# A change to a kernel

A Trainium2 kernel in Tile. Each change is traced through the code before it is run; then its result is given, and at the end why.

## The inputs

The reference program's inputs, by name, type and shape:

~~~text
x: float32 [8, 256, 1024]
itok_B_0_23: int32 [8]
itok_B_2_6: int32 [8]
itok_B_4_50: int32 [8]
itok_B_3_7: int32 [8]
L0_cond_W: float32 [1024, 1024]
L0_cond_b: float32 [1024]
L0_cond_lora_As: float32 [32, 1024, 16]
L0_cond_lora_Bs: float32 [32, 16, 1024]
L1_cond_W_gate: float32 [2752, 1024]
L1_cond_W_up: float32 [2752, 1024]
L1_cond_W_down: float32 [1024, 2752]
L1_cond_A_gate: float32 [1, 16, 16, 1024]
L1_cond_B_gate: float32 [1, 16, 2752, 16]
L1_cond_A_up: float32 [1, 16, 16, 1024]
L1_cond_B_up: float32 [1, 16, 2752, 16]
L1_cond_A_down: float32 [1, 16, 16, 2752]
L1_cond_B_down: float32 [1, 16, 1024, 16]
L2_cond_A: float32 [64, 1024, 16]
L2_cond_B: float32 [64, 16, 1024]
L3_cond_A: float32 [8, 1024, 16]
L3_cond_B: float32 [8, 16, 1024]
~~~

## The kernel

This version passes the check below. Parts that the changes do not touch are left out, as marked.

~~~python
from collections import defaultdict, deque
from contextlib import ExitStack
import concourse.bass as bass
import concourse.tile as tile
from concourse import mybir
from concourse._compat import with_exitstack
F32 = mybir.dt.float32
I32 = mybir.dt.int32
AF = mybir.ActivationFunctionType
ALU = mybir.AluOpType
P = 128
D = 1024
NC = D // P
HC = NC // 2
NB = 8
S = 256
R = 16
SLOTS1 = 16
SLOTS2 = 64
TB = 1024
BB = TB // S
NBLK = NB * S // TB
NN = TB // 512
F = 2752
FC = 21
# ... lines 26 to 34 stand in the diff
NBIG = 22
@with_exitstack
def kernel_body(
    ctx: ExitStack,
    tc: tile.TileContext,
    xT: bass.AP,
    tok0: bass.AP,
    tok1: bass.AP,
    tok2: bass.AP,
    tok3: bass.AP,
    w0: bass.AP,
    b0: bass.AP,
    a0: bass.AP,
# ... lines 48 to 53 stand in the diff
    au: bass.AP,
    ad: list,
    bgu: list,
    bd: bass.AP,
    a23: bass.AP,
    a2s: bass.AP,
    bb2: bass.AP,
    bb3: bass.AP,
    outT: bass.AP,
):
    nc = tc.nc
    const = ctx.enter_context(tc.tile_pool(name="const", bufs=1))
    upool = ctx.enter_context(tc.tile_pool(name="u", bufs=NBIG))
    apool = ctx.enter_context(tc.tile_pool(name="a", bufs=3))
    adpool = ctx.enter_context(tc.tile_pool(name="ad", bufs=2))
    bpool = ctx.enter_context(tc.tile_pool(name="b", bufs=1))
    bgpool = ctx.enter_context(tc.tile_pool(name="bg", bufs=2))
    tpool = ctx.enter_context(tc.tile_pool(name="t", bufs=2))
    dram = ctx.enter_context(tc.tile_pool(name="dram", bufs=1, space=bass.MemoryType.DRAM))
    ps_a = ctx.enter_context(tc.tile_pool(name="ps_a", bufs=2, space=bass.MemoryType.PSUM))
    ps_b = ctx.enter_context(tc.tile_pool(name="ps_b", bufs=1, space=bass.MemoryType.PSUM))
    ps_c = ctx.enter_context(tc.tile_pool(name="ps_c", bufs=1, space=bass.MemoryType.PSUM))
    ps_l = ctx.enter_context(tc.tile_pool(name="ps_l", bufs=4, space=bass.MemoryType.PSUM))
    def big(name):
        return upool.tile([P, BIG], F32, tag="u", name=name)
    def bank(pool, name):
        return pool.tile([P, 512], F32, tag=pool.name, name=name)
    ids = const.tile([P, 4, NB], I32, tag="ids", name="ids")
    for j, tok in enumerate((tok0, tok1, tok2, tok3)):
# ... lines 83 to 103 left out
    nc.vector.tensor_scalar(off_a, ids, float(P), part_f, op0=ALU.mult, op1=ALU.add)
    pairs = ids.rearrange("p l (k q) -> p l k q", q=2)
# ... lines 106 to 153 left out
    def gather_a(table, layer, blk, name, pool=apool, tag="a", width=NC * R):
# ... lines 155 to 166 left out
        nc.vector.scalar_tensor_tensor(t, ps, scale, mask, op0=ALU.mult, op1=ALU.mult)
# ... lines 168 to 173 left out
    def shrink(a, src, scale, name):
        ps = bank(ps_l, name)
# ... lines 176 to 180 left out
    def expand(ps, b, i, t, lo, hi, start=False):
# ... lines 182 to 189 left out
    def copy(dst, src, scale=1.0):
        nc.scalar.activation(dst, src, AF.Identity, scale=scale)
    units = []
    pending = []
    beside = deque()
    class Unit:
        def __init__(self, name, emit, share):
            self.name, self.emit, self.share = name, emit, share
            self.ahead = []
            units.append(self)
        def before(self, k, slot, f):
            self.ahead.append((k, slot, f))
        def at(self, slot, f):
            self.ahead.append((0, slot, f))
    def flush():
        while pending:
            pending.pop(0)()
    def weight_sums(engine, a11, a12, a21, a22, s):
        w = a11.shape[-1]
        s2, s3, s4 = (s[:, j * w : (j + 1) * w] for j in range(3))
        engine.tensor_sub(s3, a11, a21)
        engine.tensor_add(a21, a21, a22)
        engine.tensor_sub(s2, a21, a11)
        engine.tensor_sub(s4, a12, s2)
        return {1: a11, 2: a12, 3: s4, 4: a22, 5: a21, 6: s2, 7: s3}
    def token_sums(b11, b12, b21, b22, t1, t2, t3, t4):
        nc.vector.tensor_sub(t3, b22, b12)
        nc.vector.tensor_sub(t1, b12, b11)
# ... lines 218 to 233 stand in the diff
            self.raw, self.sums, self.tok, self.c = {}, {}, {}, {}
            self.units = []
            for s in range(len(ORDER)):
                u = Unit(f"{name}_{s}", lambda at, s=s: self.step(s, at), share[ORDER[s]])
                u.before(2 if nq == 1 else 1, 0, lambda s=s: self.load_tok(s))
                u.before(1, 1, lambda s=s: self.inner_sums(s))
                self.units.append(u)
            first = self.units[0]
            first.before(3, 0, lambda: (self.load("B11"), self.load("B12")))
            first.before(2, 0, lambda: self.load("B22"))
            first.before(1, 0, lambda: self.load("B21"))
            self.units[0].at(2, lambda: self.outer("T3", "B22", "B12", "sub"))
            self.units[1].at(3, lambda: self.outer("B12", "B12", "B11", "sub"))
            self.units[2].at(2, lambda: self.outer("B11", "T3", "B11", "add"))
            self.units[4].at(2, lambda: self.outer("B21", "B21", "B11", "sub"))
        ENDS = {2: (0, 0, "E"), 6: (0, 1, "Z"), 7: (1, 1, "Y"), 4: (1, 0, "X")}
        KEY = {1: "B11", 2: "B21", 3: "B22", 5: "B12", 6: "B11", 7: "T3", 4: "B21"}
        def load(self, key):
            t = big(f"w_{self.name}_{key}")[:, : self.nq * 1024]
            self.raw[key] = t
            self.load_raw(key, t)
        def load_tok(self, s):
            i = ORDER[s]
            self.tok[i] = []
            for kk in range(2):
                t = big(f"tk_{self.name}_{s}_{kk}")[:, : 7 * S]
                nc.sync.dma_start(out=t, in_=toks[self.blk][PLACE[i], kk])
                self.tok[i].append(t)
        def weights(self, i):
            return self.raw[self.KEY[i]].rearrange("p (q s m) -> p q s m", q=self.nq, s=4)
        def outer(self, out, a, b, op):
            if out not in self.raw:
                self.raw[out] = big(f"w_{self.name}_{out}")[:, : self.nq * 1024]
            f = nc.gpsimd.tensor_sub if op == "sub" else nc.gpsimd.tensor_add
            for q in range(self.nq):
                c = slice(q * 1024, (q + 1) * 1024)
                f(self.raw[out][:, c], self.raw[a][:, c], self.raw[b][:, c])
        def inner_sums(self, s):
            i = ORDER[s]
            w = self.weights(i)
            t = big(f"sw_{self.name}_{s}")[:, : self.nq * 1024]
            t = t.rearrange("p (s q m) -> p s q m", s=4, q=self.nq)
            m11, m12, m21, m22 = (w[:, :, j, :] for j in range(4))
            s1, s2, s3, s4 = (t[:, j] for j in range(4))
            nc.gpsimd.tensor_add(s1, m21, m22)
            nc.gpsimd.tensor_sub(s2, s1, m11)
            nc.gpsimd.tensor_sub(s3, m11, m21)
            nc.gpsimd.tensor_sub(s4, m12, s2)
            self.sums[i] = {1: m11, 2: m12, 3: s4, 4: m22, 5: s1, 6: s2, 7: s3}
# ... lines 283 to 304 stand in the diff
                1: ("X", None),
                2: ("E", "X"),
                3: ("Z", None),
                5: ("Y", None),
                6: ("X", "X"),
                7: ("X", "X"),
                4: ("X", "X"),
            }[i]
            if to not in self.c:
                self.result(to)
            out = self.c[to]
            old = self.c[base] if base else None
            def view(c, r, k):
                return c[:, :, r, 1 - k, :]
            def first(r, k, ps):
                if old is None:
                    copy(view(out, r, k), ps)
                else:
                    nc.vector.tensor_add(view(out, r, k), view(old, r, k), ps)
            def more(r, k, ps):
                nc.vector.tensor_add(view(out, r, k), view(out, r, k), ps)
                whole(r, k)
# ... lines 327 to 332 left out
            pa = half(ps_a, "pa")
# ... lines 334 to 336 left out
            pc = half(ps_c, "pc")
# ... lines 338 to 348 left out
            pb = half(ps_b, "pb")
# ... lines 350 to 355 left out
            def last():
                block(pa, 4)
                first(1, 0, pa)
                whole(1, 0)
                if i in self.ENDS:
# ... lines 361 to 366 stand in the diff
    def prepare_tokens(blk, kk, h):
        def add(cost, f):
            beside.append((cost, f))
        t = {}
        def outer():
            for n in ("sa", "sb"):
                t[n] = big(f"{n}_{blk}_{kk}").rearrange("p (i c t) -> p i c t", i=2, c=2)
        flat = [x.rearrange("p i c t -> p i (c t)") for x in h]
        def v(n, i):
            return t[n][:, i].rearrange("p c t -> p (c t)")
        add(0, outer)
        add(1.22, lambda: nc.vector.tensor_add(v("sa", 0), flat[1][:, 0], flat[1][:, 1]))
        add(1.22, lambda: nc.vector.tensor_sub(v("sa", 1), v("sa", 0), flat[0][:, 0]))
        add(1.22, lambda: nc.vector.tensor_sub(v("sb", 0), flat[0][:, 0], flat[1][:, 0]))
        add(1.22, lambda: nc.vector.tensor_sub(v("sb", 1), flat[0][:, 1], v("sa", 1)))
        def inner(n, get, place, count):
            def start():
                b = get().rearrange("p i c (j t) -> p i (c j) t", j=2)
                t[n, "b"] = b
                t[n, "t"] = big(f"tt_{n}_{blk}_{kk}")[:, : count * 1024].rearrange(
                    "p (i s t) -> p i s t", i=count, s=4
# ... lines 388 to 398 left out
            cost = 0.42 if count == 1 else 0.69
            sub, plus = nc.vector.tensor_sub, nc.vector.tensor_add
            b12, b11, b22, b21 = (b_(j) for j in range(4))
            t1, t2, t3, t4 = (t_(j) for j in range(4))
            add(0, start)
            add(cost, lambda: op(sub, 2, b22, b12))
            add(cost, lambda: op(sub, 0, b12, b11))
            add(cost, lambda: op(plus, 1, t3, b11))
            add(cost, lambda: op(sub, 3, b21, t2))
            def store():
                nc.sync.dma_start(
                    out=toks[blk][place : place + count, kk, :, 3 * S :].rearrange("i p t -> p i t"),
                    in_=t[n, "t"].rearrange("p i s t -> p i (s t)"),
                )
            add(0, store)
        inner("h0", lambda: h[0], 0, 2)
        inner("sa", lambda: t["sa"], 2, 2)
        inner("sb", lambda: t["sb"], 4, 2)
        inner("h1", lambda: h[1][:, 1:2], 6, 1)
# ... lines 418 to 426 stand in the diff
        st = sts[blk]
        def load_x():
            st["x"] = xs = [[None] * NN for _ in range(NC)]
            t = {}
            for n in range(NN):
                for h in range(2):
                    t[n, h] = big(f"x_{blk}_{n}_{h}").rearrange("p (c t) -> p c t", c=HC)
                for i, k in enumerate(arrival):
                    xs[k][n] = t[n, k // HC][:, k % HC, :]
# ... lines 436 to 441 left out
        def sum_x(c):
            xs = st["x"]
            t = big(f"xt_{blk}_{c}").rearrange("p (j t) -> p j t", j=4)
            b = xs[c] + xs[c + HC]
            token_sums(*b, *(t[:, j] for j in range(4)))
            st.setdefault("xm", {})[c] = {
                1: b[0], 2: b[2], 3: b[3], 4: t[:, 3], 5: t[:, 0], 6: t[:, 1], 7: t[:, 2]
            }
        def x1(k, n):
            key = "x1", n, k % 2
            if key not in st:
                st[key] = big(f"x1_{blk}_{n}_{k % 2}").rearrange(
                    "p (i c t) -> p i c t", i=2, c=2
                )
            return st[key][:, k // HC, (k // 2) % 2, :]
        def load_w(o):
            t = big(f"w0_{blk}_{o}").rearrange("p (j k) -> p j k", j=2)
            for j in range(2):
                nc.sync.dma_start(out=t[:, j], in_=w0[o + j * HC].rearrange("p c m -> p (c m)"))
            st["w", o] = t
# ... lines 462 to 468 stand in the diff
            nc.vector.scalar_tensor_tensor(
                x1(k, n), ps, bias[:, k : k + 1], st["x"][k][n], op0=ALU.add, op1=ALU.add
            )
        def more(k, n, ps):
            nc.vector.tensor_add(x1(k, n), x1(k, n), ps)
        def finished(kk):
            for n in range(NN):
                nc.sync.dma_start(
                    out=x1d[blk][n, kk], in_=st["x1", n, kk].rearrange("p i c t -> p (i c t)")
                )
            if blk == 0:
                prepare_tokens(blk, kk, [st["x1", n, kk] for n in range(NN)])
        def plain(o, at):
            p, x = o + HC, st["x"]
            pss = {}
            at(0)
            for n in range(NN):
                for j in (o, p):
                    pss[j, n] = bank((ps_a, ps_l)[n], f"pp_{blk}_{j}_{n}")
                for i, c in enumerate(arrival):
# ... lines 489 to 507 left out
        def job(o, at):
            p = o + HC
            w, moving = st["ws", o], [st["xm"][c] for c in range(HC)]
            n = f"0_{blk}_{o}"
            at(0)
            flush()
            pa, pc = bank(ps_a, f"pa_{n}"), bank(ps_c, f"pc_{n}")
            product(pa, w, moving, 1, True)
            with_bias(o, 0, pa)
            at(1)
            product(pc, w, moving, 5, True)
            with_bias(p, 1, pc)
            at(2)
            product(pa, w, moving, 6)
            with_bias(o, 1, pa)
            at(3)
            product(pc, w, moving, 3)
            at(4)
            product(pa, w, moving, 7)
            more(p, 1, pa)
            at(5)
            pb = bank(ps_b, f"pb_{n}")
            product(pb, w, moving, 2, True)
            at(6)
            product(pa, w, moving, 4)
            pl = bank(ps_l, f"pl_{n}")
            b, t = st["b0"], st["t0"]
            expand(pb, b, o, t, 0, 64)
            expand(pc, b, o, t, 64, 128)
            expand(pa, b, p, t, 0, 64)
            expand(pl, b, p, t, 64, 128, start=True)
            more(o, 0, pb)
            more(o, 1, pc)
            with_bias(p, 0, pa)
            more(p, 1, pl)
            at(7)
        for i, o in enumerate((0, 2, 1, 3)):
            if blk == 0 and i == 0:
                u = Unit("0_plain", lambda at, o=o: plain(o, at), 0)
                u.before(1, 0, lambda o=o: load_w(o))
                u.before(1, 0, load_x)
                for c in range(HC):
                    u.before(1, 0, lambda c=c: sum_x(c))
            else:
                u = Unit(f"0_{blk}_{o}", lambda at, o=o: job(o, at), 1.3)
                u.before(1, 0, lambda o=o: load_w(o))
                u.before(1, 3, lambda o=o: sum_w(o))
                if i == 0:
                    u.before(1, 0, load_x)
                    for c in range(HC):
                        u.before(1, 4 + c // 2, lambda c=c: sum_x(c))
# ... lines 559 to 564 stand in the diff
            const.tile([P, 512], F32, tag=f"td{n}", name=f"td_{blk}_{n}") for n in range(NN)
        ]
        def tables(g):
            b = bgpool.tile([P, 2, NN, P], F32, tag="bg", name=f"bgu_{blk}_{g}")
            for table in range(2):
                for n in range(NN):
# ... lines 571 to 577 left out
        def shrink_hidden(g, n, h):
            a, chunks = st["ad", g]
            ps = bank(ps_l, f"pd_{blk}_{g}_{n}")
            for r in range(len(h)):
                shrink_into(ps, r, a, chunks, r, n, h[r], True, True)
            rows, td = slice(0, 32 * len(h)), st["td"][n]
            if g == REST:
                nc.vector.memset(td, 0.0)
            nc.vector.tensor_add(td[rows], td[rows], ps[rows])
        def expand_gu(table, n, g, r, ps, cols=slice(0, P), outs=slice(0, P)):
# ... lines 588 to 596 left out
        def job(g):
            held = {}
            def raw(key, t):
                nc.sync.dma_start(out=t, in_=wgu[g][int(key[1]) - 1, int(key[2]) - 1])
            def done(n, table, c):
                c = c.rearrange("p q i j t -> p (q i) (j t)")
                lo = {}
                def lora():
                    for r in range(4):
                        lo[r] = bank(ps_l, f"pl_{blk}_{g}_{n}_{table}_{r}")
                        expand_gu(table, n, g, r, lo[r])
                last = (n, 1 - table) in held
                other = held.get((n, 1 - table))
                held[n, table] = c
                def each(f, *get):
                    for r in range(4):
                        beside.append((0.69, lambda r=r: f(*(x(r) for x in get))))
                def at(t):
                    return lambda r: t[:, r]
                def bank_of(r):
                    return lo[r]
                add_, mul = nc.vector.tensor_add, nc.vector.tensor_mul
                beside.append((0, lora))
                if table == 1:
                    each(add_, bank_of if last else at(c), at(c), bank_of)
                else:
                    for r in range(4):
                        beside.append((0.69, lambda r=r: add_(c[:, r], c[:, r], lo[r])))
                        beside.append(
                            (0, lambda r=r: nc.scalar.activation(lo[r], c[:, r], AF.Sigmoid))
                        )
                    each(mul, bank_of if last else at(c), at(c), bank_of)
# ... lines 629 to 642 stand in the diff
            held = {}
            def raw(key, t):
                kh, table = int(key[1]) - 1, int(key[2]) - 1
                if table == 0:
                    nc.sync.dma_start(out=t, in_=wrem[kh, 0])
                    return
                nc.sync.dma_start(out=t[:, :512], in_=wrem[kh, 1, :, :512])
                w = t[:, 512:].rearrange("p (c m) -> p c m", m=P)
                for j in range(2):
                    a = st["agu"][j].rearrange("p b (r c) -> p c (b r)", c=NC)
                    nc.scalar.copy(
                        w[:, :, j * BB * R : (j + 1) * BB * R], a[:, kh * HC : (kh + 1) * HC, :]
                    )
            def done(n, table, c):
                c = c.rearrange("p q i j t -> p (q i) (j t)")
                held[n, table] = c
                if (n, 1 - table) not in held:
                    return
                g, u = held[n, 0], held[n, 1]
# ... lines 662 to 666 left out
                def spread(j):
                    src = slice(64 * j + 32 * n, 64 * j + 32 * n + 32)
                    ps = bank(ps_l, f"pt_{blk}_{n}_{j}")
# ... lines 670 to 674 left out
                def lora():
# ... lines 676 to 679 left out
                    for j in range(2):
                        half = slice(FR * j, FR * j + FR)
# ... lines 682 to 686 left out
                left = slice(0, FR)
# ... lines 688 to 690 left out
                def multiply(to, x, y):
                    beside.append((0.69, lambda: nc.vector.tensor_mul(to(), x(), y())))
                beside.append((0, lora))
                beside.append((0.69, lambda: nc.vector.tensor_add(g[:, 0], g[:, 0], lo[0])))
                beside.append((0.69, lambda: nc.vector.tensor_add(u[:, 0], u[:, 0], lo[1])))
                beside.append((0.69, lambda: nc.vector.tensor_add(g[:, 1], g[:, 1], lo[2])))
                beside.append((0, gates))
                for a, b, c in ((g[:, 0], 0, slice(0, P)), (g[left, 1], 2, left)):
                    multiply(lambda b=b, c=c: lo[b][c], lambda a=a: a, lambda b=b, c=c: lo[b][c])
                multiply(lambda: hr[:, 0, n], lambda: u[:, 0], lambda: lo[0])
                multiply(lambda: hr[left, 1, n], lambda: u[left, 1], lambda: lo[2][left])
                beside.append((1.2, hidden))
            q = Quads(blk, f"1_{blk}_r", 1, raw, done, SHARE_REST)
            def shrink_tables():
                st["agu"] = [
                    gather_a(t, 1, blk, f"agu_{blk}_{j}") for j, t in enumerate((ag, au))
                ]
            q.units[0].ahead.insert(0, (3, 0, shrink_tables))
            q.units[0].before(2, 0, lambda: tables(REST))
        rest()
        for g in range(REST):
# ... lines 712 to 734 stand in the diff
                t = big(f"ht_{blk}_{g}").rearrange("p (j t) -> p j t", j=4)
# ... lines 736 to 744 stand in the diff
                for j in range(2)
# ... lines 746 to 752 stand in the diff
                }
                for k in range(2)
            ]
        def rank_rows():
            for n in range(NN):
                rows = slice(64 + 32 * n, 96 + 32 * n)
                t = big(f"rr_{blk}_{n}").rearrange("p (r t) -> p r t", r=4)[rows]
                for r in range(4):
                    copy(t[:, r], st["td"][n][32 * r : 32 * r + 32], 0.5)
                nc.vector.tensor_add(t[:, 0:2], t[:, 0:2], t[:, 2:4])
                nc.vector.tensor_add(t[:, 0], t[:, 0], t[:, 1])
                nc.vector.tensor_mul(st["hr"][rows, 1, n], t[:, 0], mask[rows])
        def load_w(o, g):
            t = big(f"wd_{blk}_{g}_{o}")
# ... lines 767 to 773 stand in the diff
                gather(wr, bd, off_d[:, blk : blk + 1])
                nc.sync.dma_start(out=wr[:FR], in_=wrest)
# ... lines 776 to 791 stand in the diff
            pa, pc = bank(ps_a, f"pa_{n}"), bank(ps_c, f"pc_{n}")
            product(pa, w, moving, 1, True)
            more(o, 0, pa)
            at(1)
            product(pc, w, moving, 5, True)
            more(p, 1, pc)
            at(2)
            flush()
            at(3)
            product(pa, w, moving, 6)
            more(o, 1, pa)
            at(4)
            product(pc, w, moving, 3)
            more(o, 1, pc)
            at(5)
            pb = bank(ps_b, f"pb_{n}")
            product(pb, w, moving, 2, True)
            more(o, 0, pb)
            at(6)
            product(pa, w, moving, 7)
            more(p, 1, pa)
            at(7)
            def last():
                product(pa, w, moving, 4)
                more(p, 0, pa)
            pending.append(last)
        def tables23():
# ... lines 819 to 823 left out
            ps = bank(ps_l, f"pba_{blk}")
            for c in range(NC):
                for n in range(NN):
                    both = slice(2 * n * R, 2 * (n + 1) * R)
# ... lines 828 to 834 left out
            ba = st["ba"] = const.tile([P, P], F32, tag="ba", name=f"ba_{blk}")
# ... lines 836 to 842 left out
        def shrink23(chunks):
            if chunks[0] == 0:
                st["p23"] = bank(ps_l, f"p23_{blk}")
            for c in chunks:
                for r in range(4):
                    shrink_into(
                        st["p23"],
                        r,
                        (st["b2"], st["b3"])[r % 2],
                        NC,
                        c,
                        r // 2,
                        st["x2"][c][r // 2],
                        c == 0,
                        c == NC - 1,
                    )
        def last_layers():
            flush()
            x2 = st["x2"]
            shrink23([HC - 1, NC - 1])
            ps = st["p23"]
            t = rank_out(ps, 1.0, f"t2_{blk}")
            nc.tensor.matmul(ps, st["ba"], t, start=False, stop=True, skip_group_check=True)
            t = rank_out(ps, 1.0, f"t23_{blk}")
            for o in range(NC):
                pss = [bank(ps_l, f"p23_{blk}_{o}_{n}") for n in range(NN)]
                for n in range(NN):
                    expand(pss[n], st["a23"], o, t, 64 * n, 64 * n + 64, start=True)
                for n in range(NN):
                    nc.vector.tensor_add(x2[o][n], x2[o][n], pss[n])
                    at = blk * TB + n * 512
                    nc.scalar.dma_start(
                        out=outT[o * P : (o + 1) * P, at : at + 512], in_=x2[o][n]
                    )
        def next_tokens(kk):
            h = []
            for n in range(NN):
                t = big(f"xn_{blk}_{n}_{kk}")
# ... lines 881 to 904 stand in the diff
    for blk in range(NBLK):
        gate_up(blk)
        down_projection(blk)
    hooks = defaultdict(list)
    for i, u in enumerate(units):
        for k, slot, f in u.ahead:
            hooks[(i - k, slot) if i >= k else (-1, 0)].append(f)
    for f in hooks[-1, 0]:
        f()
    for i, u in enumerate(units):
        def at(slot):
            for f in hooks.pop((i, slot), ()):
                f()
            spent = 0
            while beside and spent < u.share:
                cost, f = beside.popleft()
                f()
                spent += cost
        u.emit(at)
        for slot in sorted(s for j, s in list(hooks) if j == i):
# ... lines 925 to 939 left out
def kernel(**inputs):
# ... lines 941 to 947 left out
    bg, bu = (g[f"L1_cond_B_{k}"][0].transpose(0, 2, 1) for k in ("gate", "up"))
    gate, up = g["L1_cond_W_gate"].T, g["L1_cond_W_up"].T
    down = g["L1_cond_W_down"].T
    a_down = g["L1_cond_A_down"][0].transpose(0, 2, 1)
    def expand_gu(f0, f1):
        t = np.stack([x[:, :, f0:f1] for x in (bg, bu)])
        t = np.pad(t, ((0, 0), (0, 0), (0, 0), (0, 4 * P - (f1 - f0))))
        return np.ascontiguousarray(t.reshape(-1, P))
    def quads(tables, q):
        w = np.stack(tables).reshape(2, 2, 2, 2, P, q, 2, P)
        w = w.transpose(1, 0, 4, 5, 6, 2, 3, 7)
        return np.ascontiguousarray(w.reshape(2, 2, P, -1))
    def shrink_down(lo, hi):
        a = a_down[:, lo:hi]
        return _shrink(np, np.pad(a, ((0, 0), (0, -(hi - lo) % P), (0, 0))))
    def pairs(f0, f1):
        w = _weight(np, down[f0 * P : f1 * P])
        w = np.stack([w[:HC], w[HC:]], 1)
        w = w.transpose(0, 2, 1, 3, 4)
# ... lines 967 to 972 stand in the diff
        "xT": np.ascontiguousarray(g["x"].reshape(NB * S, D).T),
        "tok0": g["itok_B_0_23"],
        "tok1": g["itok_B_2_6"],
        "tok2": g["itok_B_4_50"],
        "tok3": g["itok_B_3_7"],
        "w0": _weight(np, g["L0_cond_W"].T),
        "b0": np.ascontiguousarray(g["L0_cond_b"].reshape(NC, P).T),
        "a0": _shrink(np, g["L0_cond_lora_As"]),
        "bb0": expands(g["L0_cond_lora_Bs"]),
        "wgu": [
# ... lines 983 to 989 stand in the diff
        "ad": [shrink_down(lo, hi) for lo, hi in _groups()],
        "bgu": [expand_gu(lo, hi) for lo, hi in _groups()],
        "bd": expands(g["L1_cond_B_down"][0].transpose(0, 2, 1)),
        "a23": np.concatenate([expands(g[f"L{i}_cond_A"].transpose(0, 2, 1)) for i in (2, 3)]),
        "a2s": _shrink(np, g["L2_cond_A"]),
        "bb2": _shrink(np, g["L2_cond_B"].transpose(0, 2, 1)),
        "bb3": _shrink(np, g["L3_cond_B"].transpose(0, 2, 1)),
# ... lines 997 to 999 left out
    def declare(name, a):
        sent[name] = np.ascontiguousarray(a)
        return nc.dram_tensor(
            name, a.shape, mybir.dt.from_np(a.dtype), kind="ExternalInput"
        ).ap()
    for name, a in arrays.items():
        if isinstance(a, list):
            args[name] = [declare(f"in_{name}_{i}_dram", part) for i, part in enumerate(a)]
# ... lines 1008 to 1015 left out
~~~

## The check

Each version is built for the chip and then run in the instruction-level simulator with its race detector on. The run must end, and the outputs must be finite and agree with the reference within bounds. A version can fail by a data race, a semaphore race, a deadlock, NaN or inf, wrong values, a read of memory that it has not written, or a refusal by the build. The simulator fills memory that was never written with NaN and refuses most reads of bytes that still belong to an earlier tile. Tile gives a tile its slot at its first write; tiles of one tag take their slots in the order in which the code first writes them, while other ready work may be reordered; a deadlock over slots is found when the kernel is built. The race detector takes semaphore waits and drains, with what follows from them, as order. Queue order serves between TensorE's matmuls and transposes, except in the row-tile case below; on another engine it does not order a compute instruction's write after an earlier compute instruction's read, whatever the distance. It also counts as data races, when nothing orders them, two engines on one PSUM bank and 32-partition quadrant, reads included; two matmuls from different row tiles of one tiling mode into one bank and quadrant; and two Pool instructions in which different Q7 cores both read or both write the same 16 partitions, the cores being counted from each operand's start partition. A wait on an engine's compute instruction covers its earlier compute instructions. Most reads of SBUF or PSUM bytes last written under another tensor's name are refused, padding included.

## Change 1, to the kernel above

~~~diff
--- before.py
+++ after.py
@@ -26,9 +26,12 @@
 FR = F - FC * P
 GROUPS = ((0, 4), (4, 8), (8, 12), (12, 16), (16, 20), (20, 21))
 REST = len(GROUPS) - 1
+KQ = 4
 PLACE = {1: 0, 2: 1, 5: 2, 6: 3, 7: 4, 3: 5, 4: 6}
 SLOT = {1: 0, 3: 1, 2: 2, 5: 3, 6: 4, 7: 5, 4: 6}
 ORDER = (1, 2, 3, 5, 6, 7, 4)
+HPLACE = {1: 0, 2: 1, 3: 2, 5: 3, 6: 4, 7: 5, 4: 6}
+WPLACE = {5: 0, 6: 1, 7: 2, 3: 3}
 SHARE = {1: 1.1, 2: 0.8, 3: 1.1, 5: 0.7, 6: 0.3, 7: 0.3, 4: 0.8}
 SHARE_REST = {1: 0.5, 2: 0.3, 3: 0.5, 5: 0.3, 6: 0.2, 7: 0.2, 4: 0.3}
 BIG = 2048
@@ -48,6 +51,7 @@
     bb0: bass.AP,
     wgu: list,
     wrem: bass.AP,
+    wd2: bass.AP,
     wd: list,
     wrest: bass.AP,
     ag: bass.AP,
@@ -218,16 +222,17 @@
         nc.vector.tensor_add(t2, t3, b11)
         nc.vector.tensor_sub(t4, b21, t2)
     def product(ps, w, moving, j, start=False):
-        for k, m in enumerate(moving):
+        for k, (v, m) in enumerate(zip(w, moving)):
             nc.tensor.matmul(
                 ps,
-                w[j][:, k * P : (k + 1) * P],
+                v[j],
                 m[j],
                 start=start and k == 0,
                 stop=k == len(moving) - 1,
                 skip_group_check=True,
             )
     class Quads:
+        deep = 2
         def __init__(self, blk, name, nq, load_raw, done, share):
             self.blk, self.name, self.nq = blk, name, nq
             self.load_raw, self.done = load_raw, done
@@ -283,22 +288,28 @@
         def result(self, key):
             t = big(f"c_{self.name}_{key}")[:, : self.nq * 1024]
             self.c[key] = t.rearrange("p (q i j t) -> p q i j t", q=self.nq, i=2, j=2)
+        def operands(self, i):
+            w, tok = self.sums.pop(i), self.tok.pop(i)
+            return (
+                lambda j, q, kk: w[j][:, q, kk * P : (kk + 1) * P],
+                lambda j, kk: tok[kk][:, SLOT[j] * S : (SLOT[j] + 1) * S],
+            )
         def step(self, s, at):
             i, nq = ORDER[s], self.nq
             n = f"{self.name}_{s}"
-            w, tok = self.sums.pop(i), self.tok.pop(i)
+            w, tok = self.operands(i)
             def half(pool, name):
                 t = pool.tile([P, 512], F32, tag=pool.name, name=f"{name}_{n}")
                 return t[:, : nq * S].rearrange("p (q t) -> p q t", q=nq)
             def block(ps, j, start=False):
                 for q in range(nq):
-                    for kk in range(2):
+                    for kk in range(self.deep):
                         nc.tensor.matmul(
                             ps[:, q, :],
-                            w[j][:, q, kk * P : (kk + 1) * P],
-                            tok[kk][:, SLOT[j] * S : (SLOT[j] + 1) * S],
+                            w(j, q, kk),
+                            tok(j, kk),
                             start=start and q == 0 and kk == 0,
-                            stop=kk == 1,
+                            stop=kk == self.deep - 1,
                             skip_group_check=True,
                         )
             to, base = {
@@ -361,6 +372,84 @@
                     n, table, key = self.ENDS[i]
                     self.done(n, table, self.c.pop(key))
             pending.append(last)
+    class Down(Quads):
+        deep = KQ
+        LIE = {1: (0, 0), 5: (0, 1), 6: (1, 0), 3: (1, 1), 2: (2, 0), 7: (2, 1)}
+        def __init__(self, blk, name, done):
+            self.blk, self.name, self.nq, self.done = blk, name, 2, done
+            self.c, self.w, self.h, self.both, self.ps = {}, {}, {}, {}, {}
+            self.units = []
+            for s in range(len(ORDER)):
+                u = Unit(f"{name}_{s}", lambda at, s=s: self.step(s, at), 0.7)
+                u.before(2, 5, lambda s=s: self.load_first(s))
+                u.before(1, 0, lambda s=s: self.load_second(s))
+                u.before(1, 1, lambda s=s: self.sum_weights(s))
+                for k, slot in enumerate((3, 4, 5, 6)):
+                    u.before(1, slot, lambda s=s, k=k: self.sum_tokens(s, k))
+                self.units.append(u)
+        def source(self, i, k):
+            c = slice(k * 1024, (k + 1) * 1024)
+            if i in WPLACE:
+                return wsum[WPLACE[i], :, c]
+            return wd2[{1: 0, 2: 1, 4: 3}[i], :, c]
+        def tiles(self, kind, s, count):
+            return [
+                big(f"{kind}{j}_{self.name}_{s}").rearrange("p (a c) -> p a c", a=2)
+                for j in range(count)
+            ]
+        def load_first(self, s):
+            i = ORDER[s]
+            w, h = self.tiles("dw", s, 2), self.tiles("dh", s, 2)
+            self.w[s], self.h[s] = w, h
+            tok = hk[self.blk][HPLACE[i]]
+            nc.sync.dma_start(out=w[0][:, 0], in_=self.source(i, 0))
+            nc.sync.dma_start(out=w[0][:, 1], in_=self.source(i, 2))
+            nc.sync.dma_start(out=h[0], in_=tok[:, 0:2])
+            nc.sync.dma_start(out=h[1][:, 1], in_=tok[:, 3])
+        def load_second(self, s):
+            i = ORDER[s]
+            self.w[s] += self.tiles("dx", s, 1)
+            self.h[s] += self.tiles("dk", s, 1)
+            both = self.both[s] = self.tiles("db", s, 1)[0]
+            nc.sync.dma_start(out=both[:, 1], in_=self.source(i, 3))
+            nc.sync.dma_start(out=self.w[s][2][:, 0], in_=self.source(i, 1))
+            nc.sync.dma_start(out=self.h[s][2][:, 0], in_=hk[self.blk][HPLACE[i]][:, 2])
+        def sum_weights(self, s):
+            w = self.w[s]
+            a11, a21, a12, a22 = w[0][:, 0], w[0][:, 1], w[2][:, 0], self.both[s][:, 1]
+            s2, s4, s3 = w[1][:, 0], w[1][:, 1], w[2][:, 1]
+            nc.gpsimd.tensor_sub(s3, a11, a21)
+            nc.gpsimd.tensor_add(a21, a21, a22)
+            nc.gpsimd.tensor_sub(s2, a21, a11)
+            nc.gpsimd.tensor_sub(s4, a12, s2)
+        def sum_tokens(self, s, k):
+            h, both = self.h[s], self.both[s]
+            c = slice(k // 2 * 512, k // 2 * 512 + 512)
+            b11, b12, b21, b22 = h[0][:, 0, c], h[0][:, 1, c], h[2][:, 0, c], h[1][:, 1, c]
+            if k % 2 == 0:
+                t1 = self.ps[s] = bank(ps_l, f"pt_{self.name}_{s}_{k}")
+                copy(t1, b12)
+                nc.vector.tensor_sub(h[2][:, 1, c], b22, t1)
+                nc.vector.tensor_sub(t1, t1, b11)
+                copy(b12, t1)
+            else:
+                t1, t2 = self.ps[s], bank(ps_l, f"pu_{self.name}_{s}_{k}")
+                nc.vector.tensor_sub(t2, b22, t1)
+                copy(h[1][:, 0, c], t2)
+                nc.vector.tensor_sub(both[:, 0, c], b21, t2)
+        def operands(self, i):
+            s = ORDER.index(i)
+            w, h, both = self.w.pop(s), self.h.pop(s), self.both.pop(s)
+            def place(tiles, j, a):
+                if j == 4:
+                    return both[:, a]
+                t, b = self.LIE[j]
+                return tiles[t][:, b]
+            def weights(j, q, kk):
+                return place(w, j, 1).rearrange("p (k q m) -> p k q m", k=KQ, q=2)[:, kk, q]
+            def tokens(j, kk):
+                return place(h, j, 0).rearrange("p (k t) -> p k t", k=KQ)[:, kk]
+            return weights, tokens
     toks = [
         dram.tile([7, 2, P, 7 * S], F32, tag=f"toks{b}", name=f"toks{b}") for b in range(NBLK)
     ]
@@ -418,9 +507,22 @@
     x1d = [
         dram.tile([NN, 2, P, BIG], F32, tag=f"x1d{b}", name=f"x1d{b}") for b in range(NBLK)
     ]
-    hd = [
-        dram.tile([len(GROUPS), NN, P, BIG], F32, tag=f"hd{b}", name=f"hd{b}") for b in range(NBLK)
+    hd = [dram.tile([NN, P, BIG], F32, tag=f"hd{b}", name=f"hd{b}") for b in range(NBLK)]
+    hk = [
+        dram.tile([7, P, 4, KQ * S], F32, tag=f"hk{b}", name=f"hk{b}") for b in range(NBLK)
     ]
+    wsum = dram.tile([4, P, 2 * BIG], F32, tag="wsum", name="wsum")
+    def sum_down(c):
+        t = big(f"wo_{c}").rearrange("p (j c) -> p j c", j=4)
+        cols = slice(c * 512, (c + 1) * 512)
+        nc.gpsimd.dma_start(out=t, in_=wd2[:, :, cols].rearrange("j p c -> p j c"))
+        a11, a12, a21, a22 = (t[:, j] for j in range(4))
+        nc.gpsimd.tensor_add(a22, a21, a22)
+        nc.gpsimd.tensor_sub(a21, a11, a21)
+        nc.gpsimd.tensor_sub(a11, a22, a11)
+        nc.gpsimd.tensor_sub(a12, a12, a11)
+        for j, x in enumerate((a22, a11, a21, a12)):
+            nc.gpsimd.dma_start(out=wsum[j, :, cols], in_=x)
     sts = [{} for _ in range(NBLK)]
     arrival = [c + h for c in range(HC) for h in (0, HC)]
     def layer0(blk):
@@ -462,7 +564,10 @@
         def sum_w(o):
             t = st["w", o]
             a = [t[:, j, h * 512 : (h + 1) * 512] for j in (0, 1) for h in (0, 1)]
-            st["ws", o] = weight_sums(nc.vector, *a, big(f"sw0_{blk}_{o}"))
+            w = weight_sums(nc.vector, *a, big(f"sw0_{blk}_{o}"))
+            st["ws", o] = [
+                {j: x[:, c * P : (c + 1) * P] for j, x in w.items()} for c in range(HC)
+            ]
         def first_shrink():
             st["t0"] = shrink(st["a0"], st["x"], 2.0, f"t0_{blk}")
         def with_bias(k, n, ps):
@@ -559,6 +664,9 @@
                     u.at(4, first_shrink)
             if i % 2:
                 u.at(8, lambda kk=o % 2: finished(kk))
+            if blk or i:
+                for c in ((), (0,), (1,), (2,), (3,), (4,), (5,), (6, 7))[blk * HC + i]:
+                    u.at(1, lambda c=c: sum_down(c))
     def gate_up(blk):
         st = sts[blk]
         st["td"] = [
@@ -629,14 +737,56 @@
                 if last:
                     u = c if table == 1 else other
                     each(mul, at(u), at(other), bank_of)
+                    def send(place, t, kh):
+                        nc.sync.dma_start(
+                            out=hk[blk][place, :, :, g * S : (g + 1) * S],
+                            in_=t[:, 2 * kh : 2 * kh + 2].rearrange("p r (j t) -> p (r j) t", j=2),
+                        )
                     def store():
-                        nc.sync.dma_start(
-                            out=hd[blk][g, n], in_=u.rearrange("p r t -> p (r t)")
-                        )
+                        if g == KQ:
+                            nc.sync.dma_start(
+                                out=hd[blk][n], in_=u.rearrange("p r t -> p (r t)")
+                            )
+                            return
+                        held["h", n] = u
+                        for kh in (0, 1) if n == 0 else (1,):
+                            send(n + kh, u, kh)
                     beside.append((2.0, store))
                     beside.append(
                         (0.7, lambda: shrink_hidden(g, n, [u[:, r] for r in range(4)]))
                     )
+                    if g == KQ or n == 0:
+                        return
+                    for _ in range(2):
+                        beside.append((9, lambda: None))
+                    ps = {}
+                    def half(kq):
+                        b11, b12 = held["h", 0][:, kq], u[:, kq]
+                        b21, b22 = held["h", 0][:, 2 + kq], u[:, 2 + kq]
+                        def one():
+                            t1 = ps[kq] = bank(ps_l, f"po_{blk}_{g}_{kq}")
+                            copy(t1, b12)
+                            nc.vector.tensor_sub(b12, b22, t1)
+                        def two():
+                            nc.vector.tensor_sub(ps[kq], ps[kq], b11)
+                        def three():
+                            t2 = bank(ps_l, f"pv_{blk}_{g}_{kq}")
+                            nc.vector.tensor_sub(t2, b22, ps[kq])
+                            copy(b22, ps[kq])
+                            copy(b11, t2)
+                            ps[kq] = t2
+                        def four():
+                            nc.vector.tensor_sub(b21, b21, ps[kq])
+                        for f in (one, two, three, four):
+                            beside.append((0.69, f))
+                    def send_sums():
+                        send(HPLACE[7], u, 0)
+                        send(HPLACE[5], u, 1)
+                        send(HPLACE[6], held["h", 0], 0)
+                        send(HPLACE[4], held["h", 0], 1)
+                    half(0)
+                    half(1)
+                    beside.append((0, send_sums))
             q = Quads(blk, f"1_{blk}_{g}", 2, raw, done, SHARE)
             q.units[0].before(3, 0, lambda: tables(g))
         def rest():
@@ -712,23 +862,30 @@
             job(g)
     def down_projection(blk):
         st = sts[blk]
-        def load_x2():
-            st["x2"] = [[None] * NN for _ in range(NC)]
+        st["x2"] = [[None] * NN for _ in range(NC)]
+        x2 = st["x2"]
+        def done(mh, n, c):
+            c = c.rearrange("p q i j t -> p (q i) (j t)")
+            x1 = big(f"x2_{blk}_{mh}_{n}").rearrange("p (c i t) -> p i c t", c=2, i=2)
+            for kk in range(2):
+                nc.sync.dma_start(
+                    out=x1[:, kk],
+                    in_=x1d[blk][n, kk, :, mh * 1024 : (mh + 1) * 1024].rearrange(
+                        "p (c t) -> p c t", c=2
+                    ),
+                )
+            for k in range(HC):
+                x2[mh * HC + k][n] = c[:, k]
+                beside.append(
+                    (0.69, lambda k=k: nc.vector.tensor_add(c[:, k], c[:, k], x1[:, k % 2, k // 2]))
+                )
+        Down(blk, f"d_{blk}", done)
+        def load_h():
+            st["h"] = []
             for n in range(NN):
-                for kk in range(2):
-                    t = big(f"x2_{blk}_{n}_{kk}")
-                    nc.sync.dma_start(out=t, in_=x1d[blk][n, kk])
-                    t = t.rearrange("p (i c t) -> p i c t", i=2, c=2)
-                    for k in range(kk, NC, 2):
-                        st["x2"][k][n] = t[:, k // HC, (k // 2) % 2, :]
-        def load_h(g):
-            if g == REST:
-                return
-            st["h", g] = []
-            for n in range(NN):
-                t = big(f"h_{blk}_{g}_{n}")
-                nc.sync.dma_start(out=t, in_=hd[blk][g, n])
-                st["h", g].append(t.rearrange("p (r t) -> p r t", r=4))
+                t = big(f"h_{blk}_{n}")
+                nc.sync.dma_start(out=t, in_=hd[blk][n])
+                st["h"].append(t.rearrange("p (r t) -> p r t", r=4))
         def sum_h(g):
             if g == REST:
                 h = st["hr"]
@@ -736,9 +893,9 @@
                 b = [h[:, c, n] for c in (0, 1) for n in (0, 1)]
                 t1, t2, t3, t4 = (t[:, j] for j in range(4))
                 token_sums(*b, t1, t2, t3, t4)
-                st["hm", g] = [{1: b[0], 2: b[2], 3: b[3], 4: t4, 5: t1, 6: t2, 7: t3}]
+                st["hm"].append({1: b[0], 2: b[2], 3: b[3], 4: t4, 5: t1, 6: t2, 7: t3})
                 return
-            h = st["h", g]
+            h = st["h"]
             b = [h[n][:, 2 * i : 2 * i + 2, :] for i in (0, 1) for n in (0, 1)]
             ta, tb = (
                 big(f"ht_{blk}_{g}_{j}").rearrange("p (j c t) -> p j c t", j=2, c=2)
@@ -746,7 +903,7 @@
             )
             t1, t2, t3, t4 = ta[:, 0], tb[:, 0], ta[:, 1], tb[:, 1]
             token_sums(*b, t1, t2, t3, t4)
-            st["hm", g] = [
+            st["hm"] = [
                 {
                     1: b[0][:, k], 2: b[2][:, k], 3: b[3][:, k],
                     4: t4[:, k], 5: t1[:, k], 6: t2[:, k], 7: t3[:, k],
@@ -767,7 +924,7 @@
             k = 1 if g == REST else 2
             nc.sync.dma_start(
                 out=t[:, : (2 if g == REST else 4) * k * P],
-                in_=wd[g][o].rearrange("p c m -> p (c m)"),
+                in_=wd[g - KQ][o].rearrange("p c m -> p (c m)"),
             )
             if g == REST and o == 0:
                 wr = st["wr"] = big(f"wr_{blk}")[:, :D]
@@ -776,16 +933,20 @@
             st["w", o, g] = t
         def sum_w(o, g):
             t, p = st["w", o, g], o + HC
+            k = 1 if g == REST else 2
             if g == REST:
                 wr = st["wr"]
                 a = t[:, :P], wr[:, o * P : (o + 1) * P], t[:, P : 2 * P], wr[:, p * P : (p + 1) * P]
             else:
                 a = [t[:, j * 2 * P : (j + 1) * 2 * P] for j in range(4)]
-            st["ws", o, g] = weight_sums(nc.gpsimd, *a, t[:, 1024:])
-        def job(o, g, at):
-            p, x2 = o + HC, st["x2"]
-            w, moving = st["ws", o, g], st["hm", g]
-            n = f"2_{blk}_{g}_{o}"
+            w = weight_sums(nc.gpsimd, *a, t[:, 1024:])
+            st.setdefault(("ws", o), []).extend(
+                {j: x[:, c * P : (c + 1) * P] for j, x in w.items()} for c in range(k)
+            )
+        def job(o, at):
+            p = o + HC
+            w, moving = st["ws", o], st["hm"]
+            n = f"2_{blk}_{o}"
             def more(k, j, ps):
                 nc.vector.tensor_add(x2[k][j], x2[k][j], ps)
             at(0)
@@ -881,24 +1042,21 @@
                 nc.sync.dma_start(out=t, in_=x1d[blk + 1][n, kk])
                 h.append(t.rearrange("p (i c t) -> p i c t", i=2, c=2))
             prepare_tokens(blk + 1, kk, h)
-        for g in range(len(GROUPS)):
-            for o in range(HC):
-                u = Unit(f"2_{blk}_{g}_{o}", lambda at, o=o, g=g: job(o, g, at), 0.4)
+        for o in range(HC):
+            u = Unit(f"2_{blk}_{o}", lambda at, o=o: job(o, at), 0.6)
+            for g in (KQ, REST):
                 u.before(2, 0, lambda o=o, g=g: load_w(o, g))
                 u.before(1, 3, lambda o=o, g=g: sum_w(o, g))
-                if blk + 1 < NBLK and g in (1, 3) and o == 1:
-                    u.at(0, lambda g=g: next_tokens(g // 2))
-                if o == 0:
-                    u.before(3, 0, lambda g=g: load_h(g))
-                    if g == 0:
-                        u.before(1, 0, load_x2)
-                    if g == REST:
-                        u.before(3, 4, rank_rows)
-                    u.before(1, 4, lambda g=g: sum_h(g))
-                    if g == REST:
-                        u.before(4, 5, tables23)
-                elif g == REST:
-                    u.at(5, lambda o=o: shrink23([o - 1, o - 1 + HC]))
+            if o == 0:
+                u.before(3, 4, rank_rows)
+                u.before(2, 0, load_h)
+                u.before(1, 2, lambda: sum_h(KQ))
+                u.before(1, 5, lambda: sum_h(REST))
+                u.before(2, 5, tables23)
+            else:
+                u.at(5, lambda o=o: shrink23([o - 1, o - 1 + HC]))
+            if blk + 1 < NBLK and o < 2:
+                u.at(0, lambda o=o: next_tokens(o))
         units[-1].at(9, last_layers)
     for blk in range(NBLK):
         layer0(blk)
@@ -967,6 +1125,8 @@
         return np.ascontiguousarray(w.reshape(HC, P, -1, P))
     whole = FC * P
     last = slice(whole - P, whole)
+    down2 = down[: KQ * 4 * P].reshape(KQ, 2, 2, P, 2, 2, 2, P)
+    down2 = down2.transpose(4, 1, 3, 6, 2, 0, 5, 7)
     g_rest = np.concatenate([gate[:, last], gate[:, whole:], up[:, whole:]], 1)
     u_rest = np.concatenate([up[:, last], np.zeros((D, P), up.dtype)], 1)
     arrays = {
@@ -983,7 +1143,8 @@
             quads([gate[:, f0 * P : f1 * P], up[:, f0 * P : f1 * P]], 2) for f0, f1 in GROUPS[:-1]
         ],
         "wrem": quads([g_rest, u_rest], 1),
-        "wd": [pairs(f0, f1) for f0, f1 in GROUPS],
+        "wd2": np.ascontiguousarray(down2.reshape(4, P, -1)),
+        "wd": [pairs(f0, f1) for f0, f1 in GROUPS[KQ:]],
         "wrest": np.ascontiguousarray(down[whole:]),
         "ag": _shrink(np, g["L1_cond_A_gate"][0].transpose(0, 2, 1)),
         "au": _shrink(np, g["L1_cond_A_up"][0].transpose(0, 2, 1)),
~~~

### Trace

1. The hunks, in order.
- Constants KQ=4, HPLACE, WPLACE. A new input `wd2`.
- `product` now takes a list of per-chunk dicts.
- `Quads` gains `deep` and `operands`.
- New class `Down`: seven "u" tiles per step, PSUM from `ps_l`, reads of `wd2`, `wsum`, `hk`.
- DRAM: `hd` shrinks, `hk` and `wsum` are new. `sum_down(c)` fills `wsum` from hooks in the layer-0 units.
- `gate_up`: `store` sends to `hk`, and `half(0/1)` plus `send_sums` go into `beside` behind two 9-cost fillers.
- `down_projection`: seven Down units, then only four units `2_{blk}_{o}` at share 0.6. `x2` becomes the c tiles, and `next_tokens` is hooked to o=0 and o=1.
- Host: `wd2` layout, and `wd` cut to groups 4 and REST.

2. `wsum` coverage. The list indexed by `blk * HC + i` is (), 0, 1, 2, 3, 4, 5, (6,7), so c=0..7 are each done once, 512 columns each, 4096 = 2*BIG. All lie in layer 0, before any `load_first`. `for j, x in enumerate((a22, a11, a21, a12))` holds s1, s2, s3, s4. WPLACE gives 5:0, 6:1, 7:2, 3:3, which agrees. The in-place sequence a22=a21+a22, a21=a11-a21, a11=a22-a11, a12=a12-a11 gives the same sums as `weight_sums`. The Pool operands start at partition 0 throughout, so each Q7 core keeps its own 16 partitions. Closed.

3. Operand places in Down. j=1 is h[0][0], 5 is h[0][1], 6 is h[1][0], 3 is h[1][1], 2 is h[2][0], 7 is h[2][1], and 4 is `both[:, 0]`. `sum_tokens` for k=0: t1=b12, h[2][1]=b22-b12 (t3), t1=b12-b11 copied to h[0][1] (t1). For k=1: t2=b22-t1 equals t3+b11, copied to h[1][0], and b21-t2 goes to `both[:, 0]`. k=2,3 repeat this on columns 512..1023. Every place is written before `operands`. Each DVE subtract has at most one PSUM input, and the PSUM writes are fp32, as the Trainium skill's PSUM page requires. The weights match in the same way: `both[:, 1]` is a22. Closed.

4. Is `hk` written before it is read? Step 0 of Down is read two units ahead at slot 5, in unit 5 of group 4. The last group that writes `hk` is group 3, and its `done(1,0)` is queued when its last pending piece is flushed in group 4. The cost there is 12 items of 0.69, store 2.0, shrink 0.7, 9, 9, and 8 items of 0.69. At share 1.1 or 0.8 two 0.69 items go per slot: 6 slots, then 1, then 2 for shrink and fillers, then 4, so about 13 slots. The number of slots in `step` is partly left out, but five units of them lie before the read. `send_sums` then precedes it. Closed on a count of three or more slots a unit.

5. Slots of tag "u", 22. At D5 (Down unit 5) slot 0 the live tiles taken in the down phase are 7 for step 5, 7 for step 6, 1 of step 4, c tiles 4, wd 2, `wr` 1: 22, then `load_h` asks for 2 more. Is that a cycle? The release of the step-4 and step-5 tiles needs only matmuls into existing PSUM and c tiles, with no later "u" tile, and that work may move ahead. The printed lines show no cycle. The final units are also crowded, but h, ht and wd are released by matmuls, which themselves take no new "u" tile.

6. Now `beside` in the four new units, which replace 24. `if blk + 1 < NBLK and o < 2: u.at(0, lambda o=o: next_tokens(o))`; NBLK = 8*256/1024 = 2, so this runs for blk=0. `next_tokens(0)` is called at slot 0 of O0 and `next_tokens(1)` at slot 0 of O1. Each ends in `prepare_tokens(blk + 1, kk, h)`, which only appends to `beside`. Question: are these queues emptied before `toks[1]` is read?

7. The reader. Units are created by `gate_up(blk)` then `down_projection(blk)`, so the unit after O3 is the first of block 1's `rest`, R0. It has nq=1, so `u.before(2 if nq == 1 else 1, 0, lambda s=s: self.load_tok(s))` places `load_tok(0)` at slot 0 of O2. It reads `toks[self.blk][PLACE[i], kk]` for kk=0 and 1 with i=1, hence `toks[1][0, 0]` and `toks[1][0, 1]`, all 7*S columns.

8. The writer. Columns `3 * S :` of places 0 and 1 come from the `store` of `inner("h0", ..., 0, 2)`. Its queue position per kk is four outer items of 1.22, four of 0.69, then the store. For kk=1 these stand behind all of kk=0: 4 items at 1.22, 12 at 0.69, 4 at 0.42.

9. The drain. `while beside and spent < u.share` with share 0.6: an item of 0.69 or 1.22 ends the slot, so one such item goes per slot, and two of 0.42. `job(o, at)` calls at(0) to at(7), 8 slots. kk=0 needs 4+12+2 = 18 slots, and kk=1 needs 8 more before its h0 store: 26 slots after O0 slot 0, before counting the x2 adds that `done` also queues. O0 and O1 offer 16. The hooks of a slot run ahead of its drain, so O2 slot 0 reads first. At that point kk=0 has had its h0 store (after 8 slots), and kk=1 has had nothing.

10. Could an earlier write cover those bytes? `toks` has a separate tag per block, and the block-0 call in `finished` is guarded by `if blk == 0` and writes `toks[0]`. The former code queued kk=1 in group 3, nine units before the same read, with about 72 slots. Lines 925 onwards are left out, but the visible part after `u.emit(at)` only visits remaining slots above 7, and O0 and O1 have no such hooks. Tile derives dependencies from the order of the trace, so a read traced before its producer does not wait for it; the later store waits for the read instead. R1, read at O3 slot 0 (place 1), meets the same gap.

11. Weighing. Steps 2 to 4 close. Step 5 leaves slot pressure without a demonstrated cycle, so a build deadlock remains only a lesser possibility. Steps 6 to 10 give a certain fault on every schedule: the load of `toks[1][0, 1]` takes DRAM columns 3*S and up that nothing has written. The forecast is that the simulator meets this as a read of unwritten memory, before NaN could reach an output.

Verdict before the run: it reads memory that it has not written, or goes out of bounds (chance of passing: 5 in 100).

### Result

The version deadlocked.

~~~text
DeadlockException: Deadlock detected!
Tile td_1_0_163 (needed by I-5333, InstMemset from kernel.py::693) is waiting for a slot of tag 'td0' of pool 'const' (bufs=1); all of that tag's slots are held by td_0_0_161.
Tile td_1_1_164 (needed by I-5427, InstMemset from kernel.py::693) is waiting for a slot of tag 'td1' of pool 'const' (bufs=1); all of that tag's slots are held by td_0_1_162.
Tile ba_1_8534 (needed by I-8535, InstMemset from kernel.py::997) is waiting for a slot of tag 'ba' of pool 'const' (bufs=1); all of that tag's slots are held by ba_0_4474.
Tile bgu_0_1_1548 (needed by I-1551, InstDMACopy from kernel.py::152) is waiting for a slot of tag 'bg' of pool 'bg' (bufs=2); all of that tag's slots are held by bgu_0_0_1117, bgu_0_5_805.
Tile ad_0_1_1561 (needed by I-1564, InstDMACopy from kernel.py::152) is waiting for a slot of tag 'ad' of pool 'ad' (bufs=2); all of that tag's slots are held by ad_0_0_1130, ad_0_5_818.
Tile a23_0_4414 (needed by I-4417, InstDMACopy from kernel.py::152) is waiting for a slot of tag 'b' of pool 'b' (bufs=1); all of that tag's slots are held by b0_1_488.
Tile bb3_0_4431 (needed by I-4434, InstDMACopy from kernel.py::152) is waiting for a slot of tag 'a' of pool 'a' (bufs=3); all of that tag's slots are held by agu_0_0_693, agu_0_1_706, bb2_0_4418.
Tile x1_1_1_0_612 (needed by I-613, InstTensorScalarPtr from kernel.py::574) is waiting for a slot of tag 'u' of pool 'u' (bufs=22); all of that tag's slots are held by sa_0_1_584, sb_0_1_585, sw0_0_1_328, sw0_0_2_293, sw0_0_3_404, sw0_1_0_527, w0_0_1_298, w0_0_2_225, w0_0_3_362, w0_1_0_452, w0_1_2_581, x1_0_0_1_375, x1_0_1_1_393, x1_1_0_0_594, x_1_0_0_455, x_1_0_1_456, x_1_1_0_465, x_1_1_1_466, xt_1_0_536, xt_1_1_541, xt_1_2_551, xt_1_3_556.
If the tiles on a line above must be live at the same time, raise bufs= for their tag or give some of them another tag.
  line 1172, in kernel: with tile.TileContext(nc) as tc:
~~~

## Trying a fix

The last line shows w0_0_1, w0_0_2, w0_0_3 and sw0_0_1, sw0_0_2, sw0_0_3 among the 22 holders of 'u', although no xt_0 tile remains. `layer0` stores lists under `st["ws", o]`. In `down_projection`, `st.setdefault(("ws", o), []).extend(` finds them in the same `st`, so `zip` gives `job` the layer-0 weights. They must survive until block 0's down jobs, starving x1_1_1_0; the other lines follow from the stall. That `setdefault` set it off. A repair must separate the lists; a new down key does so without touching layer 0. Steps 6 to 10 found another printed fault, late `next_tokens`; its queue also delays `done(1, 0)`'s x2 adds past `shrink23`. Hooks six and five units before units 0 and 1 land in Down units 1 and 3, before both readers.

~~~diff
--- before.py
+++ after.py
@@ -941,10 +941,10 @@
                 a = [t[:, j * 2 * P : (j + 1) * 2 * P] for j in range(4)]
             w = weight_sums(nc.gpsimd, *a, t[:, 1024:])
-            st.setdefault(("ws", o), []).extend(
+            st.setdefault(("wsd", o), []).extend(
                 {j: x[:, c * P : (c + 1) * P] for j, x in w.items()} for c in range(k)
             )
         def job(o, at):
             p = o + HC
-            w, moving = st["ws", o], st["hm"]
+            w, moving = st["wsd", o], st["hm"]
             n = f"2_{blk}_{o}"
             def more(k, j, ps):
@@ -1057,5 +1057,5 @@
                 u.at(5, lambda o=o: shrink23([o - 1, o - 1 + HC]))
             if blk + 1 < NBLK and o < 2:
-                u.at(0, lambda o=o: next_tokens(o))
+                u.before(6 - o, 0, lambda o=o: next_tokens(o))
         units[-1].at(9, last_layers)
     for blk in range(NBLK):
~~~

Layer-0 weights now end with layer 0, freeing six tiles in block 0, and each down product pairs its three weight chunks with three moving chunks. Some 35 slots drain the backlog and both token halves, well before the reads. The new risk is five to seven token tiles beside the Down tiles in a tag of 22; step tiles once allocated need no further 'u' tile but a new c tile in steps 0 to 3, and no cycle appears. Left-out lines and untested Down arithmetic keep the forecast moderate. Chance of passing: 62 in 100.

The patched version gave wrong values.

~~~text
output 0 (8, 256, 1024): relative error 9.124e-01 (under 2e-2 is asked for); farthest at (2, 128, 444): 19.086851119995117 for -22.304155349731445
~~~

### A second try, on top of the first

The build and run now finish, so the slot fault is gone; a numeric fault it hid now shows. `step` writes through `c[:, :, r, 1 - k, :]`: column half k=0 lands in position 1. `toks` suits this, since `b12, b11, b22, b21 = (b_(j) for j in range(4))` calls position 0 the second column. `hk` stores `p (r j) t` in natural order, and `load_first` puts j=0 in h[0][:, 0], used as b11. Each Down result therefore has its 256-token halves exchanged, mixing batches 2 and 3 among others, while x1 and the last four units stay unexchanged. The new loads set it off. A repair must load b12, b11, b22, b21 from positions 0 to 3. Loading is the better place, because left-out `whole` shares the result layout.

~~~diff
--- before.py
+++ after.py
@@ -405,6 +405,7 @@
             nc.sync.dma_start(out=w[0][:, 0], in_=self.source(i, 0))
             nc.sync.dma_start(out=w[0][:, 1], in_=self.source(i, 2))
-            nc.sync.dma_start(out=h[0], in_=tok[:, 0:2])
-            nc.sync.dma_start(out=h[1][:, 1], in_=tok[:, 3])
+            nc.sync.dma_start(out=h[0][:, 0], in_=tok[:, 1])
+            nc.sync.dma_start(out=h[0][:, 1], in_=tok[:, 0])
+            nc.sync.dma_start(out=h[1][:, 1], in_=tok[:, 2])
         def load_second(self, s):
             i = ORDER[s]
@@ -414,5 +415,5 @@
             nc.sync.dma_start(out=both[:, 1], in_=self.source(i, 3))
             nc.sync.dma_start(out=self.w[s][2][:, 0], in_=self.source(i, 1))
-            nc.sync.dma_start(out=self.h[s][2][:, 0], in_=hk[self.blk][HPLACE[i]][:, 2])
+            nc.sync.dma_start(out=self.h[s][2][:, 0], in_=hk[self.blk][HPLACE[i]][:, 3])
         def sum_weights(self, s):
             w = self.w[s]
~~~

With b11 and b21 taken from position 1, column k=0 of every inner product returns to position 1, so the Down results line up with x1 and the remaining units. Outer sums act on each position alone and need no change. One extra load per step adds no tile. A recount of weight chunks, host axes and output chunks found no second mismatch; a fault in left-out accumulation lines is the remaining risk. Chance of passing: 86 in 100.

The patched version passed the check.

The build and check now pass; not run on a chip. The patch cures the fault, but no run tested the `next_tokens` move alone. It gives up late token preparation. `load_tok` still relies on slot counts. The first try's "Some 35 slots" is an estimate, since part of the slots of `step` stand in left-out lines. "A repair must load" is false: reordering in `send` would do. `whole` sharing the layout was guessed.

## Why change 1 failed

A "u" tile stays live until its last traced reader, so a stale entry in a shared dict pins a slot when later code reads its tile through it. By the check's rule, first writes of one tag keep code order, so those readers' own tiles could not come first. The old three-part key `st["ws", o, g]` kept the phases apart.

The second fault has its own rule: a block product must take its operands in the order in which its results are placed, unless the code that uses the results allows for the exchange. The old down code formed its own sums over n and never passed through `view`.

On a chip. The build stops while the instructions are being ordered, so no program exists and nothing reaches a chip.

The trace in hindsight. No step visited the renamed key. Step 1 lists the `down_projection` hunk without `st.setdefault(("ws", o), [])`, although `st["ws", o] = [` stands in the layer-0 hunk and both functions take `st = sts[blk]`. Comparing the two, then the list length of 4 with three `moving` entries, shows the stale read.

Step 5, "The printed lines show no cycle", counted only tiles of the down phase and assumed that layer-0 tiles were gone. Step 11 rested on this count when it ranked a build deadlock as a lesser possibility and forecast a read of unwritten memory.

Steps 6 to 10 found a real gap by the printed arithmetic, but no run showed it: the build stopped first, and the first try already moved `next_tokens`. The patched version queues both calls in Down units.

Step 3 closed operand places but never followed them to the outputs. Reading `view`, with its `1 - k`, beside `b11` from `h[0][:, 0, c]` shows the swapped token halves. The first try's run ended in wrong values, and the patched version, which changed only those loads, passed.

To carry over. When a change drops a component from a dictionary key or turns assignment into `setdefault(...).extend`, list every writer of that key in the shared dict and compare list lengths where `zip` would cut silently. A stale entry that is still read also lengthens the life of its tiles, so recount the slots of that tag. When a new class reuses another's result code, follow each operand's position through to the output.
